# A change to a kernel

A Trainium2 kernel in raw Bass. Each change is traced through the code before it is run; then its result is given, and at the end why.

## The inputs

From the reference program:

~~~python
kernel_name = 'mk_adaln_ffn_d1_seqx_r8_5de5d0'
~~~

The reference program's inputs, by name, type and shape:

~~~text
x: float32 [32, 32, 256]
cond_2048: float32 [32, 256]
L0_cond_ada_w: float32 [256, 1536]
L0_cond_ada_b: float32 [1536]
L0_cond_qkv_w: float32 [256, 6144]
L0_cond_qkv_b: float32 [6144]
L0_cond_out_w: float32 [2048, 256]
L0_cond_out_b: float32 [256]
L0_cond_ffn_w1: float32 [256, 1024]
L0_cond_ffn_b1: float32 [1024]
L0_cond_ffn_w2: float32 [1024, 256]
L0_cond_ffn_b2: float32 [256]
L0_ffn_w1: float32 [1024, 256]
L0_ffn_g1: float32 [256]
L0_ffn_w2: float32 [1024, 256]
L0_ffn_g2: float32 [256]
L0_ffn_w3: float32 [256, 1024]
L0_ffn_g3: float32 [1024]
~~~

## The kernel

This version passes the check below. Parts that the changes do not touch are left out, as marked.

~~~python
from contextlib import ExitStack
import concourse.bass as bass
from concourse import mybir
F32 = mybir.dt.float32
F32R = mybir.dt.float32r
BF16 = mybir.dt.bfloat16
ALU = mybir.AluOpType
ACT = mybir.ActivationFunctionType
AX = mybir.AxisListType
P = 128
LN_EPS = 1e-6
RMS_EPS = 1e-8
# ... lines 13 to 18 left out
    def __init__(self, sem, start=0):
        self.sem, self.start, self.n = sem, start, 0
# ... lines 21 to 24 left out
def adaln_bitffn(nc, x, cond, ada_w, ada_b, qkv_w, qkv_b, out_w, out_b, ffn_w1, ffn_b1, ffn_w2, ffn_b2,
# ... lines 26 to 36 left out
    MLP = ffn_w1.shape[1]
    MT = MLP // P
    BPT = P // TB
    SM_SCALE = float(DH) ** -0.5
    QT = 2 * P
    NQ = T // QT
    QB = QT // TB
# ... lines 44 to 60 left out
    with ExitStack() as ctx:
        def sb(name, shape, dt=F32):
            return ctx.enter_context(nc.sbuf_tensor(name, shape, dt))
        def sem(name):
            return ctx.enter_context(nc.semaphore(name))
# ... lines 66 to 76 left out
        x1_hi = sb("x1_hi", [P, KD, QT], F32R)
        x1_lo = sb("x1_lo", [P, KD, QT], F32R)
# ... lines 79 to 91 left out
        q_t = sb("q_t", [P, HG, QT])
        k_t = sb("k_t", [P, HG, QT])
# ... lines 94 to 120 left out
        x2_hi = sb("x2_hi", [P, KD, QT], F32R)
        x2_lo = sb("x2_lo", [P, KD, QT], F32R)
        h_hi = sb("h_hi", [P, MT, QT], F32R)
        h_lo = sb("h_lo", [P, MT, QT], F32R)
# ... lines 125 to 141 left out
        TW = MLP * KD
        work = sb("work", [P, 2 * TW + HG * D])
        bf_work = sb("bf_work", [P, 4 * D])
        hf = work[:, 0:MT * QT].rearrange("p (m t) -> p m t", m=MT)
# ... lines 146 to 149 left out
        x2 = work[:, 2 * TW:2 * TW + KD * QT].rearrange("p (k t) -> p k t", k=KD)
# ... lines 151 to 157 left out
        late_h = w_stage[:, 0:2 * MLP].rearrange("p (i c) -> p i c", i=2)
# ... lines 159 to 163 left out
        late_x2 = late_rows[:, 2 * D:4 * D].rearrange("p (k t) -> p k t", k=KD)
# ... lines 165 to 179 left out
        bank = [ctx.enter_context(nc.psum_tensor(f"bank{i}", [P, 512], F32)) for i in range(8)]
# ... lines 181 to 183 left out
        wide_bank = bank[5:7]
        turn_bank = bank[7]
        ffn2_bank = (turn_bank, wide_bank[0])
        late_z_banks = (wide_bank, proj_bank)
        late_hq_bank = (turn_bank, wide_bank[1])
        late_last_bank = att_bank
        end_x2_bank = att_bank
        end_ffn1_bank = (att_bank[1], att_bank[0])
        end_ffn2_bank = (out_bank, wide_bank[0])
        end_q_bank = out_bank
        end_z_banks = (proj_bank, wide_bank)
# ... lines 195 to 232 left out
        qk_hi = sem("qk_hi")
        qk_lo = sem("qk_lo")
        vw_hi = sem("vw_hi")
        vw_lo = sem("vw_lo")
        wo_hi_made = sem("wo_hi_made")
        wo_lo_made = sem("wo_lo_made")
        f1_hi_made = sem("f1_hi_made")
        f1_lo_made = sem("f1_lo_made")
        f2_hi_made = sem("f2_hi_made")
        f2_lo_made = sem("f2_lo_made")
        abs_ready = sem("abs_ready")
        abs_total = sem("abs_total")
        abs_read = sem("abs_read")
        tern_ready = sem("tern_ready")
        tern_turned = sem("tern_turned")
        tern_kept = sem("tern_kept")
        ratio_ready = sem("ratio_ready")
        ln_done = sem("ln_done")
        bv_in = sem("bv_in")
        probs_zeroed = sem("probs_zeroed")
        projected = sem("projected")
        qk_kept = sem("qk_kept")
        v_kept = sem("v_kept")
        scored = sem("scored")
        gathered = sem("gathered")
        max_ready = sem("max_ready")
        shifted = sem("shifted")
        exp_done = sem("exp_done")
        sum_ready = sem("sum_ready")
        rec_ready = sem("rec_ready")
        normed = sem("normed")
        probs_turned = sem("probs_turned")
        attended = sem("attended")
        at_hi_made = sem("at_hi_made")
        at_lo_made = sem("at_lo_made")
        out_mm = sem("out_mm")
        out_read = sem("out_read")
        gate1_read = sem("gate1_read")
        var2_ready = sem("var2_ready")
        rstd2_ready = sem("rstd2_ready")
        xn2_ready = sem("xn2_ready")
        x2_turned = sem("x2_turned")
# ... lines 275 to 280 stand in the diff
        h_hi_made = sem("h_hi_made")
        h_lo_made = sem("h_lo_made")
        ffn2_mm = sem("ffn2_mm")
        ffn2_read = sem("ffn2_read")
        gate2_read = sem("gate2_read")
        xc_ready = sem("xc_ready")
        sq_ready = sem("sq_ready")
        ms_ready = sem("ms_ready")
        rms_ready = sem("rms_ready")
        q_rounded = sem("q_rounded")
        q_ready = sem("q_ready")
        q_turned = sem("q_turned")
        q_kept = sem("q_kept")
        z_mm = sem("z_mm")
        silu_done = sem("silu_done")
        h_ready = sem("h_ready")
        hsq_ready = sem("hsq_ready")
        hms_ready = sem("hms_ready")
        hrms_ready = sem("hrms_ready")
        h_weighted = sem("h_weighted")
        end_base_made = sem("end_base_made")
        end_bias_made = sem("end_bias_made")
        hq_scaled = sem("hq_scaled")
        pool_rounded = sem("pool_rounded")
        first_half_ready = sem("first_half_ready")
        last_half_ready = sem("last_half_ready")
        last_half_kept = sem("last_half_kept")
        table_loaded = sem("table_loaded")
        hq_rounded = sem("hq_rounded")
        hq_ready = sem("hq_ready")
        hq_turned = sem("hq_turned")
        hq_kept = sem("hq_kept")
        last_mm = sem("last_mm")
        out_ready = sem("out_ready")
        out_sent = sem("out_sent")
        block = ctx.enter_context(nc.Block())
        @block.sync
        def _(sp):
            def load_qk(hg, c):
                for s in range(2):
                    c0 = s * INNER + hg * GC + c * HW
                    sp.dma_start(w_stage[:, c * CH + s * KD * HW:c * CH + (s + 1) * KD * HW].rearrange(
# ... lines 323 to 426 left out
        def _(pe):
            def three_pass(dst, pairs, start=True, stop=True, late=None):
# ... lines 429 to 431 left out
                seq = hi + (left_lo + right_lo if late is not None and late[0] == "rhs" else right_lo + left_lo)
                for i, (l, r) in enumerate(seq):
                    if late is not None and i == 2 * len(pairs):
                        pe.wait_ge(late[1], late[2])
                    mm = pe.matmul(dst, l, r, start=start and i == 0, stop=stop and i == len(seq) - 1)
                return mm
            def qk_unit(u, h, first=False, x1_late=None):
# ... lines 439 to 446 left out
                for s in range(2):
                    cols = [slice(c * CH + (s * KD + k) * HW + r * P, c * CH + (s * KD + k) * HW + (r + 1) * P)
                            for k in range(KD)]
                    mm = three_pass(proj_bank[h % 2][:, s * QT:(s + 1) * QT],
                                    [(w_hi[:, cols[k]], w_lo[:, cols[k]], x1_hi[:, k, :], x1_lo[:, k, :])
                                     for k in range(KD)], late=x1_late if s == 0 else None)
# ... lines 453 to 456 left out
            def v_unit(u, t):
# ... lines 458 to 461 left out
                tok = slice(t * P, (t + 1) * P)
                cols = [slice(SLOT + k * GC, SLOT + (k + 1) * GC) for k in range(KD)]
                three_pass(proj_bank[t][:, :],
                           [(x1_hi[:, k, tok], x1_lo[:, k, tok], w_hi[:, cols[k]], w_lo[:, cols[k]])
                            for k in range(KD)]).then_inc(projected, 1)
            def score(u, t, first=False):
# ... lines 468 to 470 left out
                tok = slice(t * P, (t + 1) * P)
                for h in range(HG):
                    mm = pe.matmul(att_bank[t][:, h * P:(h + 1) * P], q_t[:, h, tok], k_t[:, h, tok],
# ... lines 474 to 482 left out
            def out_proj(u, t, hg):
# ... lines 484 to 487 left out
                three_pass(out_bank[:, t * D:(t + 1) * D],
                           [(at_hi[:, t, h, :], at_lo[:, t, h, :], wo_hi[:, h, :], wo_lo[:, h, :])
                            for h in range(HG)], start=(hg == 0 and t == 0), stop=(hg == NG - 1 and t == 1),
                           late=("lhsT", at_lo_made, 2 * u + t + 1)).then_inc(out_mm, 1)
# ... lines 492 to 505 left out
            def x_turn(Q, slot, dst):
                pe.wait_ge(xn_ready, 2 * (Q + 1))
                for k in range(KD):
                    for j in range(2):
                        mm = pe.transpose(dst[:, k * QT + j * P:k * QT + (j + 1) * P],
# ... lines 511 to 516 left out
            side = wide_bank[1]
# ... lines 518 to 532 left out
            def tern_turn(p):
# ... lines 534 to 538 left out
                for b in range(2):
                    dst = (wide_bank[0], turn_bank)[b][:, :].bitcast(BF16)
# ... lines 541 to 545 left out
            x_turn(0, 0, turn_bank)
            first_qk_unit(0, 0, first=True)
            for hg in range(NG):
                for h in range(1 if hg == 0 else 0, HG):
                    qk_unit(hg, h, first=(hg == 0))
                if hg == 0:
                    x_turn(1, 1, wide_bank[0])
                v_unit(hg, 0)
                if hg == 3:
                    tern_turn(1)
                if hg >= 1:
                    for t in range(2):
                        attend(hg - 1, t)
                v_unit(hg, 1)
                if hg == 1:
                    tern_total(0)
                elif hg == 2:
                    tern_total(2)
                    tern_turn(0)
                elif hg == 3:
                    tern_turn(2)
                if hg == 0:
                    ada_cols(side, 3 * D, [ada2_in, ada2_in])
                else:
                    for t in range(2):
                        out_proj(hg - 1, t, hg - 1)
                for t in range(2):
                    score(hg, t, first=(hg == 0))
                if hg == 0:
                    gates()
                elif hg == 1:
                    tern_total(1)
            def x2_turn(b, dst=turn_bank):
                pe.wait_ge(xn2_ready, 2 * b + 2)
                for k in range(KD):
                    for j in range(2):
                        mm = pe.transpose(dst[:, k * QT + j * P:k * QT + (j + 1) * P],
                                          xn2[:, j, k * P:(k + 1) * P], ident[:, :])
                mm.then_inc(x2_turned, 1)
            def end_x2_turn(b, t, dst):
                pe.wait_ge(xn2_ready, 2 * b + t + 1)
# ... lines 587 to 595 stand in the diff
                        pe.wait_ge(gelu_done, MT * b + 2 * (pair - 1))
                    cols = slice(m * P, (m + 1) * P)
# ... lines 598 to 604 stand in the diff
                pe.wait_ge(h_hi_made, (MT // 2) * (b + 1))
                pe.wait_ge(f2_lo_made, 2)
                pe.wait_ge(x2_scaled, b + 1)
                tok = slice(t * P, (t + 1) * P)
                three_pass(ffn2_bank[t][:, 0:D],
                           [(h_hi[:, m, tok], h_lo[:, m, tok], f2_hi[:, m, :], f2_lo[:, m, :])
                            for m in range(MT)],
                           late=("lhsT", h_lo_made, (MT // 2) * (b + 1)) if t == 0 else None).then_inc(ffn2_mm, 1)
            def end_ffn2(b):
                last = MT // 2 - 1
                for j in range(MT // 2):
                    pe.wait_ge(h_hi_made, (MT // 2) * b + j + 1)
                    for t in range(2):
                        if j == 0 and t == 1:
                            pe.wait_ge(h_ready, 4 * b)
                        tok = slice(t * P, (t + 1) * P)
                        mm = three_pass(end_ffn2_bank[t][:, 0:D],
                                        [(h_hi[:, m, tok], h_lo[:, m, tok], f2_hi[:, m, :], f2_lo[:, m, :])
                                         for m in (2 * j, 2 * j + 1)], start=(j == 0), stop=(j == last),
                                        late=("lhsT", h_lo_made, (MT // 2) * b + j + 1) if t == 0 else None)
                        if j == last:
                            mm.then_inc(ffn2_mm, 1)
            def q_turn(b, t, bank=turn_bank):
                pe.wait_ge(q_ready, 2 * b + t + 1)
                pe.wait_ge(ffn2_read, 2 * b + 1)
                if t == 1:
                    pe.wait_ge(q_kept, 2 * b + 1)
                dst = bank[:, t * D:(t + 1) * D].bitcast(BF16)
                for i in range(2):
                    for k in range(KD):
                        mm = pe.transpose(dst[:, (i * KD + k) * P:(i * KD + k + 1) * P],
                                          q_bf[:, t, i, k * P:(k + 1) * P], ident_bf[:, :])
                mm.then_inc(q_turned, 1)
            def z_product(b, t, c, banks=wide_bank, read=None):
                if c == 0:
                    pe.wait_ge(q_kept, 2 * b + t + 1)
                if read is not None:
                    pe.wait_ge(h_ready, 4 * b + read)
                for i in range(2):
                    for k in range(KD):
                        mm = pe.matmul(banks[i][:, :], qt_bf[:, t, i * KD + k, :], w12t[:, i, k, c * MC:(c + 1) * MC],
                                       start=(k == 0), stop=(k == KD - 1))
                mm.then_inc(z_mm, 1)
            def hq_turn(b, t, dst=turn_bank, rows=hq_bf, late=False, first=False):
# ... lines 649 to 652 left out
                if late:
# ... lines 654 to 670 left out
            with pe.Fori(0, NQ - 2) as g:
# ... lines 672 to 681 left out
                x_turn(g + 2, 0, wide_bank[0])
# ... lines 683 to 693 left out
                ffn1(g)
# ... lines 695 to 726 left out
                last_product(g, 0, wide_bank[0])
# ... lines 728 to 732 left out
                last_product(g, 1, wide_bank[1])
            a, b = NQ - 2, NQ - 1
            for hg in range(NG):
                u = NG * b + hg
                if hg == 0:
                    first_qk_unit(u, b)
                for h in range(1 if hg == 0 else 0, HG):
                    qk_unit(u, h)
                    if hg == 1 and h == HG - 2:
                        x2_turn(a)
                if hg < NG - 1:
                    v_unit(u, 0)
                    for t in range(2):
                        attend(u - 1, t)
                    v_unit(u, 1)
                    if hg == 1:
                        ffn1(a)
                        pe.wait_ge(out_read, 2 * b)
                    elif hg == 2:
                        for t in range(2):
                            ffn2(a, t)
                    for t in range(2):
                        out_proj(u - 1, t, (hg - 1) % NG)
                    for t in range(2):
                        score(u, t)
                else:
                    for t in range(2):
                        attend(u - 1, t)
                    v_unit(u, 0)
                    for t in range(2):
                        score(u, t)
                    for t in range(2):
                        out_proj(u - 1, t, hg - 1)
                    q_turn(a, 0)
                    v_unit(u, 1)
            pe.wait_ge(ffn2_read, 2 * b)
            for c in range(2):
                if c == 1:
                    pe.wait_ge(v_kept, 2 * (u + 1))
                z_product(a, 0, c, late_z_banks[c])
                attend(u, c)
            for t in range(2):
                out_proj(u, t, NG - 1)
            q_turn(a, 1)
            for c in range(2):
# ... lines 778 to 784 stand in the diff
            last_product(a, 0, late_last_bank[0], late_hqt)
            q_turn(b, 0, end_q_bank)
            z_product(b, 0, 0, end_z_banks[0])
            pe.wait_ge(ffn2_read, 2 * b + 2)
            pe.wait_ge(hq_kept, 2 * a + 2)
            z_product(b, 0, 1, end_z_banks[1])
            q_turn(b, 1, end_q_bank)
            last_product(a, 1, late_last_bank[1], late_hqt)
            for c in range(2):
                z_product(b, 1, c, end_z_banks[c], read=c + 1)
            pe.wait_ge(hq_kept, 2 * b)
            hq_turn(b, 0, first=True)
            pe.wait_ge(out_ready, 2 * b - 1)
            last_product(b, 0, late_last_bank[0], part=0)
            for i in range(2):
                if i == 0:
                    pe.wait_ge(hq_ready, 2 * b + 2)
                else:
                    pe.wait_ge(last_half_ready, 1)
                for m in range(MT // 2):
                    c0 = (i * MT // 2 + m) * P
                    mm = pe.transpose(end_half_bank[i][:, 0:D].bitcast(BF16)[:, m * P:(m + 1) * P],
                                      late_hq[0][:, c0:c0 + P], ident_bf[:, :])
                mm.then_inc(hq_turned, 1)
            last_product(b, 0, late_last_bank[0], part=1)
            pe.wait_ge(out_ready, 2 * b)
            for m in range(MT):
                if m == 0:
                    pe.wait_ge(hq_kept, 2 * b + 2)
                elif m == MT // 2:
                    pe.wait_ge(last_half_kept, 1)
                mm = pe.matmul(late_last_bank[1][:, 0:D], late_hqt[:, m, :], w3t[:, m, :], start=(m == 0),
                               stop=(m == MT - 1))
            mm.then_inc(last_mm, 1)
        @block.vector
        def _(dve):
            own = Count(startup_steps)
            def after(n):
                dve.wait_ge(startup_steps, n)
            dve.wait_ge(ident_made, 2)
            dve.tensor_copy(ident_bf[:, :], ident[:, :]).then_inc(ident_bf_made, 1)
            def x_stats(i):
# ... lines 827 to 835 left out
            def x_norm(Q, slot, col):
                dve.wait_ge(rstd_ready, Q + 1)
                for t in range(2):
                    dve.tensor_scalar(xn[:, 2 * slot + t, :].unsqueeze(1), xin[:, bass.ds(2 * Q + t, 1), :],
                                      mv[:, col + t, 0:1], rstd[:, col + t:col + t + 1], ALU.subtract,
# ... lines 841 to 843 left out
            def x1_place(place):
                return x1[:, :, place * QT:(place + 1) * QT].rearrange("p k (b t) -> p k b t", b=QB)
# ... lines 846 to 852 left out
            def x1_split(Q, place):
                src = x1[:, :, place * QT:(place + 1) * QT]
                dve.tensor_copy(x1_hi[:, :, :], src).then_inc(x1_hi_made, 1)
                dve.wait_ge(x1_hi_made, Q + 1)
                dve.tensor_tensor(x1_lo[:, :, :], src, x1_hi[:, :, :].bitcast(F32), ALU.subtract).then_inc(x1_lo_made, 1)
# ... lines 858 to 866 left out
            def split_qk(u, c, first=False):
                s = slice(c * CH, (c + 1) * CH)
# ... lines 869 to 881 left out
            def tern_thresholds(p):
# ... lines 883 to 885 left out
                dve.tensor_scalar(mean, wide_bank[1][:, i:i + 1], 1.0 / (MLP * D), None, ALU.mult).then_inc(abs_read, 1)
# ... lines 887 to 898 left out
            def tern_make(p):
# ... lines 900 to 904 left out
                dve.scalar_tensor_tensor(dst, tern_stage[i], thr[:, i, 0:1], dst, ALU.is_gt,
                                         ALU.subtract).then_inc(tern_ready, 1)
# ... lines 907 to 912 left out
            def softmax_shift(u, t):
# ... lines 914 to 917 left out
                dve.tensor_tensor(sc, sc, row_max[:, t, :].unsqueeze(2).broadcast_to([P, HG, TB]),
                                  ALU.subtract).then_inc(shifted, 1)
            def softmax_norm(u, t):
# ... lines 921 to 929 left out
                for j in range(BPT):
                    r = slice(j * TB, (j + 1) * TB)
# ... lines 932 to 937 left out
            def at_low(u, t):
                dve.wait_ge(at_hi_made, 2 * u + t + 1)
                dve.tensor_tensor(at_lo[:, t, :, :], att_bank[t][:, :].rearrange("p (h c) -> p h c", h=HG),
                                  at_hi[:, t, :, :].bitcast(F32), ALU.subtract).then_inc(at_lo_made, 1)
# ... lines 942 to 964 left out
            x1_scale(1, wide_bank[0], 1)
# ... lines 966 to 969 left out
            ada_columns(1, wide_bank[1])
            dve.wait_ge(gate_mm, 1)
            dve.wait_ge(gate_bias_in, 32)
            dve.tensor_tensor(gate_rows, wide_bank[1][0:NB, :], gate_bias, ALU.add).then_inc(gate_rows_made, 1)
# ... lines 974 to 1005 left out
            for j in range(2):
                m = slice(j * MT // 2, (j + 1) * MT // 2)
                dve.wait_ge(f2_hi_made, j + 1)
                dve.tensor_tensor(f2_lo[:, m, :], f2_stage.rearrange("p (m c) -> p m c", m=MT)[:, m, :],
                                  f2_hi[:, m, :].bitcast(F32), ALU.subtract).then_inc(f2_lo_made, 1)
# ... lines 1011 to 1030 left out
            def variance(steps, col, made):
                for c in (col, col + 1):
                    n = steps.up(dve.bn_aggr(mv[:, c, :], bn[:, c, :]))
                    ffn_after(n)
                    dve.tensor_scalar(var_eps[:, c:c + 1], mv[:, c, 1:2], LN_EPS, None, ALU.add).then_inc(made, 1)
# ... lines 1036 to 1056 left out
                        ffn_after(stats[0])
                        means.append(steps.up(dve.bn_aggr(mv[:, 0, :], bn[:, 0, :])))
                    ffn_after(sums[t])
                    stats.append(steps.up(dve.bn_stats(bn[:, t, :], xa[:, t, :])))
                for t in range(2):
                    ffn_after(means[t])
                    dve.tensor_scalar(var_eps[:, t:t + 1], mv[:, t, 1:2], LN_EPS, None, ALU.add).then_inc(var2_ready, 1)
                    if t == 0:
                        ffn_after(stats[1])
                        means.append(steps.up(dve.bn_aggr(mv[:, 1, :], bn[:, 1, :])))
            def end_ffn_residual(b, t, xa):
                dve.wait_ge(ffn2_mm, 2 * b + t + 1)
                dve.tensor_tensor(ffn_tmp, end_ffn2_bank[t][:, 0:D], gate2[:, t, :], ALU.mult).then_inc(ffn2_read, 1)
                dve.wait_ge(end_bias_made, 2)
                dve.wait_ge(ffn2_read, 2 * b + t + 1)
                dve.tensor_tensor(xa[:, t, :], xa[:, t, :], ffn_tmp, ALU.add).then_inc(xc_ready, 1)
                dve.wait_ge(xc_ready, 2 * b + t + 1)
            def x2_norm(b, t, xa=xa, parts=1):
                dve.wait_ge(rstd2_ready, b + (t + 1 if parts == 2 else 1))
                dve.tensor_scalar(xn2[:, t, :], xa[:, t, :], mv[:, t, 0:1], rstd[:, t:t + 1], ALU.subtract,
                                  ALU.mult).then_inc(xn2_ready, 1)
            def x2_scale(b, src=turn_bank):
                dve.wait_ge(x2_turned, b + 1)
                def cols(j):
                    return ada_t[:, 2 * KD + j:3 * KD + j, bass.ds(b * QB, QB)].unsqueeze(3).broadcast_to([P, KD, QB, TB])
                d4 = x2.rearrange("p k (b t) -> p k b t", b=QB)
                s4 = src[:, :].rearrange("p (k b t) -> p k b t", k=KD, b=QB)
                dve.tensor_tensor(d4, s4, cols(KD), ALU.mult).then_inc(x2_scaled, 1)
                dve.wait_ge(x2_scaled, b + 1)
                dve.tensor_tensor(d4, d4, cols(0), ALU.add).then_inc(x2_ready, 1)
            def end_x2_scale(b, src):
                def cols(j, t):
                    batches = bass.ds(b * QB + t * BPT, BPT)
                    return ada_t[:, 2 * KD + j:3 * KD + j, batches].unsqueeze(3).broadcast_to([P, KD, BPT, TB])
                d4 = [late_x2[:, :, t * P:(t + 1) * P].rearrange("p k (b t) -> p k b t", b=BPT) for t in range(2)]
                for t in range(2):
                    dve.wait_ge(x2_turned, b + t + 1)
                    s4 = src[t][:, 0:KD * P].rearrange("p (k b t) -> p k b t", k=KD, b=BPT)
                    dve.tensor_tensor(d4[t], s4, cols(KD, t), ALU.mult).then_inc(x2_scaled, 1)
                for t in range(2):
                    dve.wait_ge(x2_scaled, b + t + 1)
# ... lines 1098 to 1107 stand in the diff
            def ffn_residual(b, t):
                if t == 0:
                    dve.wait_ge(gate2_in, 16 * BPT * (b + 1))
                dve.wait_ge(ffn2_mm, 2 * b + t + 1)
                dve.tensor_tensor(ffn_tmp, ffn2_bank[t][:, 0:D], b2_row[:, :], ALU.add).then_inc(ffn2_read, 1)
                dve.wait_ge(ffn2_read, 2 * b + t + 1)
                dve.tensor_tensor(ffn_tmp, ffn_tmp, gate2[:, t, :], ALU.mult).then_inc(gate2_read, 1)
                dve.wait_ge(gate2_read, 2 * b + t + 1)
                dve.tensor_tensor(xa[:, t, :], xa[:, t, :], ffn_tmp, ALU.add).then_inc(xc_ready, 1)
                dve.wait_ge(xc_ready, 2 * b + t + 1)
            def quantise_max(b, t, steps, xa=xa):
                xc = xa[:, t, :]
                n = steps.up(dve.tensor_tensor(xg[:, t], xc.unsqueeze(1).broadcast_to([P, 2, D]), g12_row[:, :, :],
                                               ALU.mult))
                dve.wait_ge(sq_ready, 2 * b + t + 1)
                dve.tensor_scalar(mean_sq[:, t:t + 1], sq_sum[:, t:t + 1], 1.0 / D, RMS_EPS, ALU.mult,
                                  ALU.add).then_inc(ms_ready, 1)
                ffn_after(n)
                return steps.up(dve.tensor_reduce(amax[:, t, :], xg[:, t], AX.X, ALU.max, apply_absolute_value=True))
            def quantise_round(b, t, steps, maxima):
                dve.wait_ge(rms_ready, 2 * b + t + 1)
                ffn_after(maxima)
                n = steps.up(dve.tensor_scalar(qmax[:, t, :], amax[:, t, :], rms[:, t:t + 1], QUANT_FLOOR, ALU.mult,
                                               ALU.max))
                ffn_after(n)
                n = steps.up(dve.reciprocal(qrec[:, t, :], qmax[:, t, :]))
                ffn_after(n)
                n = steps.up(dve.tensor_scalar(qscale[:, t, :], qrec[:, t, :], rms[:, t:t + 1], 127.0, ALU.mult,
                                               ALU.mult))
                dve.wait_ge(ln_done, 1)
                steps.up(dve.scalar_tensor_tensor(deq[:, t, :], qmax[:, t, :], 0.5 / 127.0, alpha[:, 0:2], ALU.mult,
                                                  ALU.mult))
                ffn_after(n)
                for i in range(2):
                    dve.tensor_scalar(xg[:, t, i, :], xg[:, t, i, :], qscale[:, t, i:i + 1], ROUND, ALU.mult,
                                      ALU.add).then_inc(q_rounded, 1)
            def hidden(b, t, c, banks=wide_bank, h_sb=h_sb):
                cols = slice(c * MC, (c + 1) * MC)
                dve.wait_ge(silu_done, 4 * b + 2 * t + c + 1)
                dve.scalar_tensor_tensor(h_sb[:, t, cols], banks[1][:, :], deq[:, t, 1:2], swish[:, cols],
                                         ALU.mult, ALU.mult).then_inc(h_ready, 1)
# ... lines 1149 to 1168 left out
                                           ALU.mult))
                ffn_after(n)
                scale = dve.tensor_scalar(hqscale[:, t:t + 1], hqrec[:, t:t + 1], hrms[:, t:t + 1], 127.0, ALU.mult,
                                          ALU.mult)
                if signal is None:
                    return steps.up(scale)
                scale.then_inc(signal, 1)
            def hidden_round(b, t, steps, maximum, h_sb=h_sb):
                h = h_sb[:, t, :]
                ffn_after(hidden_scales(b, t, steps, maximum))
                dve.tensor_scalar(h, h, hqscale[:, t:t + 1], ROUND, ALU.mult, ALU.add).then_inc(hq_rounded, 1)
            def output(b, t, bank):
                tile = xin[:, bass.ds(2 * b + t, 1), :]
                dve.wait_ge(last_mm, 2 * b + t + 1)
                dve.scalar_tensor_tensor(tile, bank[:, 0:D].unsqueeze(1), hdeq[:, t:t + 1], tile,
                                         ALU.mult, ALU.add).then_inc(out_ready, 1)
            with dve.Fori(0, NQ - 2) as g:
                u = NG * (g + 1)
                steps = Count(ffn_steps, FFN_STEPS * g)
                for t in range(2):
                    softmax_shift(u - 1, t)
                split_v(u)
                split_wo(u - 1)
                for t in range(2):
                    softmax_norm(u - 1, t)
                next_x_stats(g + 2, steps)
                for c in range(HALVES):
                    split_qk(u + 1, c)
                for t in range(2):
                    at_low(u - 1, t)
                dve.wait_ge(f1_lo_made, KD)
                x_norm(g + 2, 0, 2)
                for t in range(2):
                    keep_v(u, 0, t)
                split_v(u + 1)
                residual(g, steps)
                for t in range(2):
                    softmax_shift(u, t)
                for t in range(2):
                    x2_norm(g, t)
                for t in range(2):
# ... lines 1210 to 1216 stand in the diff
                for t in range(2):
                    at_low(u, t)
                keep_v(u + 1, 1, 0)
                for j in range(MT // 2):
                    h_high(g, j)
                keep_v(u + 1, 1, 1)
                split_v(u + 2)
                split_wo(u + 1)
                for t in range(2):
                    softmax_shift(u + 1, t)
                for t in range(2):
                    ffn_residual(g, t)
                    softmax_norm(u + 1, t)
                maxima = [quantise_max(g, t, steps) for t in range(2)]
                for t in range(2):
                    quantise_round(g, t, steps, maxima[t])
                for t in range(2):
                    at_low(u + 1, t)
                for c in range(HALVES):
                    split_qk(u + 3, c)
                keep_v(u + 2, 2, 0)
                hidden(g, 0, 0)
                keep_v(u + 2, 2, 1)
                hidden(g, 0, 1)
                split_wo(u + 2)
                hidden(g, 1, 0)
                softmax_shift(u + 2, 0)
                split_v(u + 3)
                softmax_shift(u + 2, 1)
                hidden(g, 1, 1)
                hidden_round(g, 0, steps, hidden_max(g, 0, steps))
                for t in range(2):
                    softmax_norm(u + 2, t)
                maximum = hidden_max(g, 1, steps)
                for t in range(2):
                    at_low(u + 2, t)
                hidden_round(g, 1, steps, maximum)
                split_qk(u + 4, 0)
                split_qk(u + 4, 1)
                for t in range(2):
                    keep_v(u + 3, 3, t)
                dve.wait_ge(projected, NPROJ * (u + NG))
                dve.wait_ge(x1_ready, g + 3)
                x1_split(g + 2, 0)
                for t in range(2):
                    output(g, t, wide_bank[t])
            assert steps.n == FFN_STEPS, steps.n
            a, b = NQ - 2, NQ - 1
            u = NG * b
            steps = Count(ffn_steps, FFN_STEPS * a)
            for t in range(2):
                softmax_shift(u - 1, t)
            split_v(u)
            split_wo(u - 1)
            for t in range(2):
                softmax_norm(u - 1, t)
            for c in range(HALVES):
                split_qk(u + 1, c)
            for t in range(2):
                at_low(u - 1, t)
            for t in range(2):
                keep_v(u, 0, t)
            split_v(u + 1)
            residual(a, steps)
            for t in range(2):
                softmax_shift(u, t)
            for t in range(2):
                x2_norm(a, t)
            split_wo(u)
# ... lines 1286 to 1292 stand in the diff
                at_low(u, t)
            keep_v(u + 1, 1, 0)
            for j in range(MT // 2):
                h_high(a, j)
            keep_v(u + 1, 1, 1)
            split_v(u + 2)
            split_wo(u + 1)
            for t in range(2):
                softmax_shift(u + 1, t)
            for t in range(2):
                softmax_norm(u + 1, t)
            for c in range(HALVES):
                split_qk(u + 3, c)
            for t in range(2):
                at_low(u + 1, t)
            for t in range(2):
                keep_v(u + 2, 2, t)
            split_v(u + 3)
            split_wo(u + 2)
            for t in range(2):
                ffn_residual(a, t)
            for t in range(2):
                softmax_shift(u + 2, t)
            for t in range(2):
                softmax_norm(u + 2, t)
            maxima = [quantise_max(a, 0, steps), None]
            for t in range(2):
                at_low(u + 2, t)
            maxima[1] = quantise_max(a, 1, steps)
            quantise_round(a, 0, steps, maxima[0])
            u = u + 3
            for t in range(2):
                softmax_shift(u, t)
            keep_v(u, 3, 0)
            softmax_norm(u, 0)
            keep_v(u, 3, 1)
            softmax_norm(u, 1)
            hidden(a, 0, 0, late_z_banks[0], late_h)
            at_low(u, 0)
            hidden(a, 0, 1, late_z_banks[1], late_h)
            at_low(u, 1)
            quantise_round(a, 1, steps, maxima[1])
            end_residual(b, steps, late_xa, xn2)
# ... lines 1336 to 1344 stand in the diff
                if j == MT // 2 - 1:
                    hidden_round(a, 1, steps, hidden_max(a, 1, steps, late_h, 2), late_h)
                h_high(b, j)
                dve.wait_ge(h_hi_made, (MT // 2) * b + j + 1)
                dve.tensor_tensor(h_lo[:, m, :], hf[:, m, :], h_hi[:, m, :].bitcast(F32), ALU.subtract).then_inc(h_lo_made, 1)
            end_ffn_residual(b, 0, late_xa)
            quantise_round(b, 0, steps, quantise_max(b, 0, steps, late_xa))
            end_ffn_residual(b, 1, late_xa)
            quantise_round(b, 1, steps, quantise_max(b, 1, steps, late_xa))
            output(a, 0, late_last_bank[0])
            for c in range(2):
                hidden(b, 0, c, end_z_banks[c])
            output(a, 1, late_last_bank[1])
            maximum = hidden_max(b, 0, steps, late_weighted, 4)
            for c in range(2):
                hidden(b, 1, c, end_z_banks[c])
            hidden_scales(b, 0, steps, maximum, hq_scaled)
            half = slice(MC, MLP)
            row, rounded = late_weighted[:, 1, :], h_sb[:, 1, half]
            dve.wait_ge(h_ready, 4 * NQ)
            n = steps.up(dve.tensor_tensor(row[:, half], h_sb[:, 1, half], g3_row[:, half], ALU.mult))
            ffn_after(n)
            maximum = hidden_max(b, 1, steps, late_weighted, 5)
            n = hidden_scales(b, 1, steps, maximum)
            ffn_after(n)
            dve.tensor_scalar(row[:, 0:MC], row[:, 0:MC], hqscale[:, 1:2], ROUND, ALU.mult, ALU.add).then_inc(hq_rounded, 1)
            dve.wait_ge(hsq_ready, 2 * NQ)
            n = steps.up(dve.tensor_scalar(rounded, row[:, half], hqscale[:, 1:2], ROUND, ALU.mult, ALU.add))
            ffn_after(n)
            dve.tensor_scalar(late_hq[0][:, half], rounded, -ROUND, None, ALU.add).then_inc(last_half_ready, 1)
            dve.wait_ge(hq_turned, 2 * b + 3)
            dve.wait_ge(last_mm, 2 * b)
            dve.tensor_copy(late_hqt[:, MT // 2:, :], end_half_bank[1][:, 0:D].bitcast(BF16).rearrange(
                "p (m t) -> p m t", m=MT // 2)).then_inc(last_half_kept, 1)
            for t in range(2):
                output(b, t, late_last_bank[t])
        @block.scalar
        def _(act):
            act.dma_start(xin[:, 0:2, :], x_d[:, 0:2, :]).then_inc(x_in[0], 16)
            act.dma_start(bias_rows[0:QKVB, :], ada_b.rearrange("(r c) -> r c", c=P)).then_inc(bias_in, 16)
            act.dma_start(bias_rows[QKVB:B1, :], qkv_b.rearrange("(r c) -> r c", c=P)).then_inc(bias_in, 16)
            act.dma_start(bias_rows[B1:NBIAS, :], ffn_b1.rearrange("(r c) -> r c", c=P)).then_inc(bias_in, 16)
            def keep_qk(u, hg, h):
                act.wait_ge(projected, NPROJ * u + h + 1)
                for s, dst in enumerate((q_t, k_t)):
                    c = QKVB + s * H + hg * HG + h
                    act.activation(dst[:, h, :], proj_bank[h % 2][:, s * QT:(s + 1) * QT], ACT.Identity,
                                   bias=bias_cols[:, c:c + 1]).then_inc(qk_kept, 1)
            def gather(u, t):
                act.wait_ge(scored, 2 * u + t + 1)
                src = att_bank[t][:, :].rearrange("p (h c) -> p h c", h=HG)
                for j in range(BPT):
                    r = slice(j * TB, (j + 1) * TB)
# ... lines 1398 to 1433 left out
            def tern_keep(p):
                i = TERN_ORDER[p]
                for b in range(2):
                    act.wait_ge(tern_turned, 2 * p + b + 1)
                    src = (wide_bank[0], turn_bank)[b][:, :].bitcast(BF16)
# ... lines 1439 to 1472 left out
            for j in range(2):
                m = slice(j * MT // 2, (j + 1) * MT // 2)
# ... lines 1475 to 1477 left out
            def x2_high(b):
                act.wait_ge(x2_ready, b + 1)
                act.copy(x2_hi[:, :, :], x2).then_inc(x2_hi_made, 1)
            def gelu(b, banks=wide_bank):
                act.wait_ge(f2_lo_made, 2)
                for m in range(MT):
                    act.wait_ge(ffn1_mm, (MT // 2) * b + m // 2 + 1)
                    act.activation(hf[:, m, :], banks[m // 2 % 2][:, (m % 2) * QT:(m % 2 + 1) * QT], ACT.Gelu,
# ... lines 1486 to 1498 left out
            def silu(b, t, c, banks=wide_bank):
# ... lines 1500 to 1502 left out
                act.activation(swish[:, c * MC:(c + 1) * MC], banks[0][:, :], ACT.Silu,
# ... lines 1504 to 1597 left out
            for c in range(2):
                silu(a, 0, c, late_z_banks[c])
# ... lines 1600 to 1602 left out
            square_hidden(a, 0, late_h, late_dump)
            for c in range(2):
                silu(a, 1, c, late_z_banks[c])
            load_table(ACT.Gelu)
            act.wait_ge(x2_ready, b + 2)
            tok = slice(P, QT)
            act.copy(x2_hi[:, :, tok], late_x2[:, :, tok]).then_inc(x2_hi_made, 1)
            square_hidden(a, 1, late_h, late_dump)
            gelu(b, end_ffn1_bank)
            load_table(ACT.Silu)
            for t in range(2):
                convert_hidden(a, t, late_h, late_hq[t], shared=False)
# ... lines 1615 to 1628 left out
            for c in range(2):
                half = slice(c * MC, (c + 1) * MC)
# ... lines 1631 to 1641 left out
        def _(pool):
# ... lines 1643 to 1650 left out
            def inv_sqrt(dst, src, made):
                pool.tensor_tensor(dst, src, minus_half[:, 0:src.shape[1]], ALU.pow).then_inc(made, 1)
# ... lines 1653 to 1655 left out
            def low_half(u, c):
                s = slice(c * CH, (c + 1) * CH)
                pool.wait_ge(qk_hi, HALVES * u + c + 1)
                pool.tensor_tensor(w_lo[:, s], w_stage[:, s], w_hi[:, s].bitcast(F32), ALU.subtract).then_inc(qk_lo, 1)
# ... lines 1660 to 1662 left out
            def low_v(u):
                pool.wait_ge(vw_hi, u + 1)
                pool.tensor_tensor(w_lo[:, SLOT:], w_stage[:, SLOT:], w_hi[:, SLOT:].bitcast(F32),
                                   ALU.subtract).then_inc(vw_lo, 1)
            def low_wo(u):
                pool.wait_ge(wo_hi_made, u + 1)
                pool.tensor_tensor(wo_lo[:, :, :], wo_stage[:, :, :], wo_hi[:, :, :].bitcast(F32),
                                   ALU.subtract).then_inc(wo_lo_made, 1)
            def low_f1(k):
                pool.wait_ge(f1_hi_made, k + 1)
                pool.tensor_tensor(f1_lo[:, k, :], f1_stage[k], f1_hi[:, k, :].bitcast(F32),
                                   ALU.subtract).then_inc(f1_lo_made, 1)
# ... lines 1675 to 1691 left out
            def h_low(b):
                for j in range(MT // 2):
                    m = slice(2 * j, 2 * j + 2)
                    pool.wait_ge(h_hi_made, (MT // 2) * b + j + 1)
                    pool.tensor_tensor(h_lo[:, m, :], hf[:, m, :], h_hi[:, m, :].bitcast(F32),
                                       ALU.subtract).then_inc(h_lo_made, 1)
# ... lines 1698 to 1758 left out
            for t in range(2):
                pool.wait_ge(hsq_ready, 2 * a + t + 1)
                h = late_h[:, t, :]
# ... lines 1762 to 1765 left out
            for t in range(2):
                for c in range(2):
                    if t + c < 2:
                        cols = slice(c * MC, (c + 1) * MC)
# ... lines 1770 to 1799 left out
~~~

## The check

Each version is built for the chip and then run in the instruction-level simulator with its race detector on. The run must end, and the outputs must be finite and agree with the reference within bounds. A version can fail by a data race, a semaphore race, a deadlock, NaN or inf, wrong values, a read of memory that it has not written, or a refusal by the build. The simulator fills memory that was never written with NaN and refuses most reads of bytes that still belong to an earlier tile.

## Change 1, to the kernel above

~~~diff
--- before.py
+++ after.py
@@ -275,6 +275,7 @@
         x2_scaled = sem("x2_scaled")
         x2_ready = sem("x2_ready")
         x2_hi_made = sem("x2_hi_made")
+        first_x2_hi_made = sem("first_x2_hi_made")
         x2_lo_made = sem("x2_lo_made")
         ffn1_mm = sem("ffn1_mm")
         gelu_done = sem("gelu_done")
@@ -587,9 +588,11 @@
                 for k in range(KD):
                     mm = pe.transpose(dst[:, k * P:(k + 1) * P], xn2[:, t, k * P:(k + 1) * P], ident[:, :])
                 mm.then_inc(x2_turned, 1)
-            def ffn1(b, banks=wide_bank, parts=1):
+            def ffn1(b, banks=wide_bank, end=False):
                 pe.wait_ge(f1_lo_made, KD)
-                pe.wait_ge(x2_hi_made, b + parts)
+                pe.wait_ge(x2_hi_made, b + 1)
+                if end:
+                    pe.wait_ge(first_x2_hi_made, 1)
                 for m in range(MT):
                     pair = m // 2
                     if m % 2 == 0 and pair >= 2:
@@ -598,7 +601,7 @@
                     mm = three_pass(banks[pair % 2][:, (m % 2) * QT:(m % 2 + 1) * QT],
                                     [(f1_hi[:, k, cols], f1_lo[:, k, cols], x2_hi[:, k, :], x2_lo[:, k, :])
                                      for k in range(KD)],
-                                    late=("rhs", x2_lo_made, b + 1) if m == 0 else None)
+                                    late=("rhs", x2_lo_made, b + (2 if end else 1)) if m == 0 else None)
                     if m % 2 == 1:
                         mm.then_inc(ffn1_mm, 1)
             def ffn2(b, t):
@@ -778,7 +781,7 @@
                 z_product(a, 1, c, late_z_banks[c], read=c + 1)
             for t in range(2):
                 end_x2_turn(b, t, end_x2_bank[t])
-            ffn1(b, end_ffn1_bank, 2)
+            ffn1(b, end_ffn1_bank, True)
             end_ffn2(b)
             for t in range(2):
                 hq_turn(a, t, late_hq_bank[t], late_hq[t], late=True)
@@ -1098,10 +1101,11 @@
                     dve.tensor_tensor(d4[t], d4[t], cols(0, t), ALU.add).then_inc(x2_ready, 1)
                 dve.wait_ge(x2_ready, b + 1)
                 tok = slice(0, P)
-                dve.tensor_copy(x2_hi[:, :, tok], late_x2[:, :, tok]).then_inc(x2_hi_made, 1)
-            def x2_low(b, x2=x2, parts=1):
-                dve.wait_ge(x2_hi_made, b + parts)
-                dve.tensor_tensor(x2_lo[:, :, :], x2, x2_hi[:, :, :].bitcast(F32), ALU.subtract).then_inc(x2_lo_made, 1)
+                dve.tensor_copy(x2_hi[:, :, tok], late_x2[:, :, tok]).then_inc(first_x2_hi_made, 1)
+            def x2_low(made, n, x2=x2, tok=slice(0, QT)):
+                dve.wait_ge(made, n)
+                dve.tensor_tensor(x2_lo[:, :, tok], x2[:, :, tok], x2_hi[:, :, tok].bitcast(F32),
+                                  ALU.subtract).then_inc(x2_lo_made, 1)
             def h_high(b, j):
                 dve.wait_ge(gelu_done, MT * b + 2 * j + 2)
                 dve.tensor_copy(h_hi[:, 2 * j:2 * j + 2, :], hf[:, 2 * j:2 * j + 2, :]).then_inc(h_hi_made, 1)
@@ -1210,7 +1214,7 @@
                     softmax_norm(u, t)
                 x2_scale(g)
                 x1_scale(g + 2, wide_bank[0], 0)
-                x2_low(g)
+                x2_low(x2_hi_made, g + 1)
                 x1_shift(g + 2, 0)
                 for c in range(HALVES):
                     split_qk(u + 2, c)
@@ -1286,7 +1290,7 @@
             for t in range(2):
                 softmax_norm(u, t)
             x2_scale(a)
-            x2_low(a)
+            x2_low(x2_hi_made, a + 1)
             for c in range(HALVES):
                 split_qk(u + 2, c)
             for t in range(2):
@@ -1336,9 +1340,10 @@
             for t in range(2):
                 x2_norm(b, t, late_xa, 2)
             end_x2_scale(b, end_x2_bank)
-            hidden(a, 1, 0, late_z_banks[0], late_h)
-            x2_low(b, late_x2, 2)
-            hidden(a, 1, 1, late_z_banks[1], late_h)
+            x2_low(first_x2_hi_made, 1, late_x2, slice(0, P))
+            x2_low(x2_hi_made, b + 1, late_x2, slice(P, QT))
+            for c in range(2):
+                hidden(a, 1, c, late_z_banks[c], late_h)
             hidden_round(a, 0, steps, hidden_max(a, 0, steps, late_h, 1), late_h)
             for j in range(MT // 2):
                 m = slice(2 * j, 2 * j + 2)
~~~

### Trace

1. The hunks, in order.
   - A new semaphore `first_x2_hi_made` is added.
   - `ffn1` swaps `parts` for `end`. It waits `x2_hi_made` at b+1, and at the end also `first_x2_hi_made` at 1.
   - The late wait in `ffn1` becomes `x2_lo_made` at b+2 at the end and stays b+1 otherwise.
   - The end call becomes `ffn1(b, end_ffn1_bank, True)`.
   - `end_x2_scale` signals its copy of `x2_hi[:, :, 0:P]` on `first_x2_hi_made`.
   - `x2_low` takes a semaphore, a value, a source and a token slice.
   - The loop call and the call for `a` become `x2_low(x2_hi_made, g + 1)` and `x2_low(x2_hi_made, a + 1)`.
   - At the end, two half `x2_low` calls precede both `hidden(a, 1, c)` calls. Before, one full call stood between them.

2. Counts of `x2_hi_made`. The visible increments on the scalar engine are `x2_high` and the tail copy `act.copy(x2_hi[:, :, tok], late_x2[:, :, tok])`.
   - One `x2_high` per block 0..a leaves a+1 = b, which agrees with the earlier waits: b+1 for block b, and b+2 when both halves signalled here.
   - Block 0 waits at 1, and block g at g+1. Block a waits at a+1.
   - At the end the tail copy raises the count to b+1. Could the first-half copy still be needed to reach b+1? No. It now signals elsewhere, and one scalar increment suffices.

3. Counts of `x2_lo_made`. Blocks 0..a give b. The end gives b+1 for tokens 0..P and b+2 for P..QT.
   - The tensor engine waits b+2 before the pass that reads `x2_lo[:, k, :]`, which spans all QT tokens.
   - Both increments come from the vector engine, and the wait needs both, so neither can meet it alone.
   - For blocks up to a, `end` is False and the value is b+1 with one increment per block, as produced.

4. `ffn1` at the end reads all of `x2_hi`. Tokens 0..P come from the vector copy, covered by `pe.wait_ge(first_x2_hi_made, 1)`. Tokens P..QT come from the scalar copy, covered by `x2_hi_made` at b+1. The first pass group uses f1_hi or f1_lo with `x2_hi`. The group with `x2_lo` begins at `i == 2 * len(pairs)` because the late kind is "rhs". Every half is signalled before its read.

5. First half of the new `x2_low`: it waits `first_x2_hi_made` at 1, which the copy just in front on the same queue raises on completion. The Trainium skill warns that a vector read after a vector write needs a semaphore, and this wait is that semaphore. The source `late_x2[:, :, 0:P]` was finished under `dve.wait_ge(x2_ready, b + 1)`. That count is b from `x2_scale` over 0..a, plus the first add.

6. Second half: is `late_x2[:, :, P:QT]`, written by the second add, complete at this read? The vector engine has not itself waited `x2_ready` at b+2. It waits `x2_hi_made` at b+1, raised by the scalar copy, which stands after `act.wait_ge(x2_ready, b + 2)`. So the add is complete through that chain, and so is the `x2_hi` half. Closed by the scalar wait.

7. Overwriting `x2_lo`: does `ffn1(a)` still read it? `end_x2_scale` waited `x2_turned` at b+1 and b+2, raised by transposes that stand after `ffn1(a)` and all of block a's products on the tensor queue. Matmuls complete in program order by the Trainium skill, so those reads are over. The two halves of `x2_lo` are disjoint, so they do not conflict with each other.

8. Could the reorder deadlock? The vector engine now waits for the scalar copy before issuing `hidden(a, 1, 0)`.
   - The scalar queue before that copy holds `silu(a, 1, 0)`, `silu(a, 1, 1)`, `load_table(ACT.Gelu)`, then the wait on `x2_ready`.
   - `silu(a, 1, c)` needs `z_product(a, 1, c)`, which waits `h_ready` at 4a+c+1. Values 4a+1 and 4a+2 come from `hidden(a, 0, 0)` and `hidden(a, 0, 1)`, issued well before.
   - The two silu calls write different halves of `swish`, and each half's previous reader is `hidden(a, 0, c)`. Data flow therefore asks for no more than 4a+2. The exact silu wait (lines 1500 to 1502) is left out.
   - `x2_ready` at b+2 comes from `end_x2_scale`, before the new calls. Its input transposes follow the z products on the tensor queue, and need only `xn2_ready` from the earlier `x2_norm`.
   - `square_hidden(a, 1, ...)`, which needs `hidden(a, 1, c)`, stands after the copy.
   No cycle shows in the printed lines.

9. Does delaying `hidden(a, 1, c)` break bank use? It reads `late_z_banks`, that is `wide_bank` and `proj_bank`. `end_ffn2` writes `out_bank` at t = 0, and `wide_bank[0]` only after `pe.wait_ge(h_ready, 4 * b)`, the value 4a+4 that `hidden(a, 1, 1)` gives. `ffn1` at the end uses `att_bank`, not these. Later users of `proj_bank` sit behind the same queue point. Closed by that wait.

10. `att_bank` holds the transposed x2 and then the `ffn1` output. Could `ffn1` overwrite it before `end_x2_scale` has read it? The scalar copy behind `x2_hi_made` follows `x2_ready` at b+2. The second add followed `dve.wait_ge(x2_scaled, b + t + 1)` with t = 1, so both multiplies out of PSUM are done. The split semaphores keep that chain.

11. The tail of the end: the `h_high(b, j)` loop, then `h_lo`, wait on `gelu_done`, and `gelu(b, end_ffn1_bank)` follows `square_hidden(a, 1)` on the scalar queue. With `hidden(a, 1, c)` issued before this loop, `square_hidden` can proceed, then gelu, then `h_high`. No step waits backwards.

12. Legality: `x2[:, :, tok]` slices the last free dimension and `late_x2` was already sliced so. The bitcast of a sliced `x2_hi` keeps 4-byte elements. All operands are in SBUF at full partitions. One added semaphore against the 256 on the core, of which some are reserved, looks small, though the total cannot be formed since declarations are left out.

13. Could another waiter rely on the old totals? A left-out line waiting `x2_hi_made` at b+2 would hang, and one waiting `x2_lo_made` at b+1 before reusing `late_x2` would race. Every printed waiter was converted, and none of this kind is visible.

14. Weighing: the riskiest new access is the second-half `x2_low` read of `late_x2[:, :, P:QT]`. It is closed by `x2_hi_made` at b+1 behind the scalar wait on `x2_ready` at b+2. The moved wait stays acyclic on the printed lines. The forecast is a pass, with residual risk in the unseen waits.

Verdict before the run: it passes the check (chance of passing: 88 in 100).

### Result

The version passed the check.

## Why change 1 passed

A near version failed with a semaphore race:

~~~text
SemaphoreRace: DVE (I-3993) waits for semaphore $189 x2_hi_made >= 4, which can be met by DVE (I-3991) (incremented it to 4) and also by Activation (I-4774) (incremented it to 5): on hardware the wait may pass after either.
~~~

From that version to this one (the hunks that bear on the fault; 4 others are left out):

~~~diff
--- before.py
+++ after.py
@@ -276,4 +276,5 @@
         x2_ready = sem("x2_ready")
         x2_hi_made = sem("x2_hi_made")
+        first_x2_hi_made = sem("first_x2_hi_made")
         x2_lo_made = sem("x2_lo_made")
         ffn1_mm = sem("ffn1_mm")
@@ -588,7 +589,9 @@
                     mm = pe.transpose(dst[:, k * P:(k + 1) * P], xn2[:, t, k * P:(k + 1) * P], ident[:, :])
                 mm.then_inc(x2_turned, 1)
-            def ffn1(b, banks=wide_bank, parts=1):
+            def ffn1(b, banks=wide_bank, end=False):
                 pe.wait_ge(f1_lo_made, KD)
-                pe.wait_ge(x2_hi_made, b + parts)
+                pe.wait_ge(x2_hi_made, b + 1)
+                if end:
+                    pe.wait_ge(first_x2_hi_made, 1)
                 for m in range(MT):
                     pair = m // 2
@@ -1099,11 +1102,9 @@
                 dve.wait_ge(x2_ready, b + 1)
                 tok = slice(0, P)
-                dve.tensor_copy(x2_hi[:, :, tok], late_x2[:, :, tok]).then_inc(x2_hi_made, 1)
-            def x2_low(b, x2=x2, parts=1):
-                for i in range(parts):
-                    tok = slice(i * QT // parts, (i + 1) * QT // parts)
-                    dve.wait_ge(x2_hi_made, b + i + 1)
-                    dve.tensor_tensor(x2_lo[:, :, tok], x2[:, :, tok], x2_hi[:, :, tok].bitcast(F32),
-                                      ALU.subtract).then_inc(x2_lo_made, 1)
+                dve.tensor_copy(x2_hi[:, :, tok], late_x2[:, :, tok]).then_inc(first_x2_hi_made, 1)
+            def x2_low(made, n, x2=x2, tok=slice(0, QT)):
+                dve.wait_ge(made, n)
+                dve.tensor_tensor(x2_lo[:, :, tok], x2[:, :, tok], x2_hi[:, :, tok].bitcast(F32),
+                                  ALU.subtract).then_inc(x2_lo_made, 1)
             def h_high(b, j):
                 dve.wait_ge(gelu_done, MT * b + 2 * j + 2)
@@ -1340,5 +1341,6 @@
                 x2_norm(b, t, late_xa, 2)
             end_x2_scale(b, end_x2_bank)
-            x2_low(b, late_x2, 2)
+            x2_low(first_x2_hi_made, 1, late_x2, slice(0, P))
+            x2_low(x2_hi_made, b + 1, late_x2, slice(P, QT))
             for c in range(2):
                 hidden(a, 1, c, late_z_banks[c], late_h)
~~~

The place most likely to break is the wait in front of each half `x2_low` at the end. Two engines fill `x2_hi`: the vector engine copies tokens 0 to P and the scalar engine copies P to QT. Both copies need only `x2_ready` (b+1 and b+2), so nothing orders one copy against the other.

In the near version both raised `x2_hi_made`, and `x2_low` waited `b + i + 1`. The message shows the first wait, `>= 4`, so b is 3. The vector increment (I-3991) or the Activation one (I-4774) could meet it. If the scalar copy came first, the count would not prove that the vector copy of tokens 0 to P had finished. The rule behind the message: an increment that a wait does not count, but that could meet it in place of one it counts, must be ordered after the wait or after the increments that the wait counts.

Here the vector copy ends in `.then_inc(first_x2_hi_made, 1)`, and `x2_low(first_x2_hi_made, 1, late_x2, slice(0, P))` waits on it. `x2_hi_made` then has only scalar increments in the printed lines, so b+1 means the second half. `ffn1` reads both halves and waits on both semaphores. Before the change, a single wait at b+2 needed both increments, so it was not ambiguous.

On a chip. No chip run of this version is shown, and a pass in the simulator leaves that open.

The trace in hindsight. The forecast was right. Step 2 decided it: the first-half copy "now signals elsewhere, and one scalar increment suffices". Steps 4 to 6 then matched each half with its own wait. Step 2 did not spell out that a shared count would have been ambiguous, which is what the near version's message shows.

One detail of step 7 is false: the transposes do not stand after all of block a's products, since `last_product(a, 0, ...)` and `last_product(a, 1, ...)` are issued after `ffn1(b, end_ffn1_bank, True)`. The conclusion holds, because `ffn1(a)`, the only printed reader of `x2_lo` in block a, does stand before them.

Step 2 rested on unprinted `x2_high` calls, step 4 on unprinted list definitions in `three_pass`, and step 8 on unprinted `silu` lines. Step 13 left unseen waiters open. The pass settles, in the simulator, the doubts about a deadlock from the moved `hidden` calls and about a left-out waiter on the old totals.

To carry over. When one wait for two producers' total is split into a wait per half, check whether unordered engines raise the same semaphore; an intermediate value then does not say which half is ready, so each half needs its own count, or the later increment must be ordered after the earlier one or after the wait for it.
